# Split load, sum and store of the last graph, and tensor-engine warm-up before the expert phase

A Trainium2 kernel in raw Bass, reviewed for correctness before it was run.

## The reference

~~~python
import numpy as np
import jax
import jax.numpy as jnp
def _softmax(x, axis=-1):
    return jax.nn.softmax(x, axis=axis)
def _gelu(x):
    return jax.nn.gelu(x, approximate=True)
def _silu(x):
    return jax.nn.silu(x)
def _sigmoid(x):
    return jax.nn.sigmoid(x)
def _layernorm(x, axis=-1, eps=1e-05):
    m = jnp.mean(x, axis=axis, keepdims=True)
    v = jnp.var(x, axis=axis, keepdims=True)
    return (x - m) / jnp.sqrt(v + eps)
def _scatter_add(tgt, idx, src, axis=0):
    return tgt.at[idx].add(src)
def _segment_sum(src, seg, n):
    return jax.ops.segment_sum(src, seg, n)
kernel_name = 'mk_adj_ffn_d1_adj_r2_a7053f'
def setup_inputs(seed: int=0):
    np.random.seed(seed)
    _w = jnp.asarray
    def _rec_inputs():
        import jax
        import jax.numpy as jnp
        _gk = jax.random.key(seed)
        x = -0.0005207 + 1.001 * jax.random.normal(jax.random.fold_in(_gk, 1), (16, 512, 128), jnp.float32)
        _a = jax.random.bernoulli(jax.random.fold_in(_gk, 2), 0.0078125, (16, 512, 512))
        adj = _a.astype(jnp.int32)
        return (x, adj)
    x, adj = _rec_inputs()
    def _L0_gnn_setup():
        import jax, jax.numpy as jnp
        import numpy as np
        B, N, F_IN, F_OUT = (1, 4096, 128, 128)
        ALPHA = 0.2
        NEG_INF = -9000000000000000.0
        key = jax.random.key(seed)
        ks = jax.random.split(key, 8)
        feat = jax.random.normal(ks[0], (B, N, F_IN), dtype=jnp.float32)
        adj = jax.random.randint(ks[1], (B, N, N), 0, 2, dtype=jnp.int32)
        s = 1.414 * (6.0 / (F_IN + F_OUT)) ** 0.5
        W = jax.random.uniform(ks[2], (F_IN, F_OUT), minval=-s, maxval=s, dtype=jnp.float32)
        a_1 = jax.random.normal(ks[3], (F_OUT, 1), dtype=jnp.float32) * 0.1
        a_2 = jax.random.normal(ks[4], (F_OUT, 1), dtype=jnp.float32) * 0.1
        a_12 = jax.random.normal(ks[5], (F_OUT, F_OUT), dtype=jnp.float32) * (1.0 / F_OUT ** 0.5)
        W_1 = jax.random.uniform(ks[6], (F_IN, F_OUT), minval=-s, maxval=s, dtype=jnp.float32)
        W_2 = jax.random.uniform(ks[7], (F_IN, F_OUT), minval=-s, maxval=s, dtype=jnp.float32)
        return {'feat': feat, 'adj': adj, 'W': W, 'a_1': a_1, 'a_2': a_2, 'a_12': a_12, 'W_1': W_1, 'W_2': W_2}
    _L0_gnn_all = _L0_gnn_setup()
    _L0_gnn_in = {k: v for k, v in _L0_gnn_all.items() if k in ('W', 'a_1', 'a_2', 'a_12', 'W_1', 'W_2')}
    del _L0_gnn_all
    def _L0_ffn_setup():
        import jax, jax.numpy as jnp
        import numpy as np
        B, S, H, F, E, K = (8, 2048, 128, 256, 16, 2)
        EPS = 1e-05
        key = jax.random.key(seed)
        ks = jax.random.split(key, 9)
        sc = 0.02
        return {'x': jax.random.normal(ks[0], (B, S, H), dtype=jnp.float32), 'gate_w': jax.random.normal(ks[1], (H, E), dtype=jnp.float32) * sc, 'gate_b': jnp.zeros((E,), dtype=jnp.float32), 'w1': jax.random.normal(ks[2], (E, H, F), dtype=jnp.float32) * sc, 'b1': jnp.zeros((E, F), dtype=jnp.float32), 'w2': jax.random.normal(ks[3], (E, F, H), dtype=jnp.float32) * sc, 'b2': jnp.zeros((E, H), dtype=jnp.float32), 'gamma': jnp.ones((H,), dtype=jnp.float32), 'beta': jnp.zeros((H,), dtype=jnp.float32)}
    _L0_ffn_all = _L0_ffn_setup()
    _L0_ffn_in = {k: v for k, v in _L0_ffn_all.items() if k in ('gate_w', 'gate_b', 'w1', 'b1', 'w2', 'b2', 'gamma', 'beta')}
    del _L0_ffn_all
    return {'x': x, 'adj': adj, 'L0_gnn_W': _L0_gnn_in['W'], 'L0_gnn_a_1': _L0_gnn_in['a_1'], 'L0_gnn_a_2': _L0_gnn_in['a_2'], 'L0_gnn_a_12': _L0_gnn_in['a_12'], 'L0_gnn_W_1': _L0_gnn_in['W_1'], 'L0_gnn_W_2': _L0_gnn_in['W_2'], 'L0_ffn_gate_w': _L0_ffn_in['gate_w'], 'L0_ffn_gate_b': _L0_ffn_in['gate_b'], 'L0_ffn_w1': _L0_ffn_in['w1'], 'L0_ffn_b1': _L0_ffn_in['b1'], 'L0_ffn_w2': _L0_ffn_in['w2'], 'L0_ffn_b2': _L0_ffn_in['b2'], 'L0_ffn_gamma': _L0_ffn_in['gamma'], 'L0_ffn_beta': _L0_ffn_in['beta']}
def reference(x, adj, L0_gnn_W, L0_gnn_a_1, L0_gnn_a_2, L0_gnn_a_12, L0_gnn_W_1, L0_gnn_W_2, L0_ffn_gate_w, L0_ffn_gate_b, L0_ffn_w1, L0_ffn_b1, L0_ffn_w2, L0_ffn_b2, L0_ffn_gamma, L0_ffn_beta):
    import jax
    import jax.numpy as jnp
    def _L0_gnn_ref(feat, adj, W, a_1, a_2, a_12, W_1, W_2):
        import jax, jax.numpy as jnp
        import numpy as np
        B, N, F_IN, F_OUT = (1, 4096, 128, 128)
        ALPHA = 0.2
        NEG_INF = -9000000000000000.0
        h = jnp.matmul(feat, W)
        Ax = jnp.matmul(h, a_1)
        Ay = jnp.matmul(h, a_2)
        A_xy = jnp.matmul(jnp.matmul(h, a_12), jnp.swapaxes(h, 1, 2))
        logits = jnp.swapaxes(Ax, 1, 2) + Ay + A_xy
        e = jax.nn.leaky_relu(logits, negative_slope=ALPHA)
        e = jnp.where(adj > 0, e, NEG_INF)
        attention = jax.nn.softmax(e, axis=-1)
        h_prime = jnp.matmul(attention, feat)
        h_out = jnp.matmul(feat, W_1) + jnp.matmul(h_prime, W_2)
        return jax.nn.elu(h_out)
    def _L0_ffn_ref(x, gate_w, gate_b, w1, b1, w2, b2, gamma, beta):
        import jax, jax.numpy as jnp
        import numpy as np
        B, S, H, F, E, K = (8, 2048, 128, 256, 16, 2)
        EPS = 1e-05
        gate_logits = x @ gate_w + gate_b
        topk_vals, topk_idx = jax.lax.top_k(gate_logits, K)
        topk_w = jax.nn.softmax(topk_vals, axis=-1)
        h = jax.nn.relu(jnp.einsum('bsh,ehf->bsef', x, w1) + b1)
        expert_out = jnp.einsum('bsef,efh->bseh', h, w2) + b2
        sel = jnp.take_along_axis(expert_out, topk_idx[:, :, :, None], axis=2)
        moe = jnp.sum(topk_w[..., None] * sel, axis=2)
        y = x + moe
        mu = jnp.mean(y, axis=-1, keepdims=True)
        var = jnp.var(y, axis=-1, keepdims=True)
        return (y - mu) / jnp.sqrt(var + EPS) * gamma + beta
    x = x + _L0_gnn_ref(_layernorm(x, axis=-1), adj, L0_gnn_W, L0_gnn_a_1, L0_gnn_a_2, L0_gnn_a_12, L0_gnn_W_1, L0_gnn_W_2)
    x = x + _L0_ffn_ref(_layernorm(x, axis=-1), L0_ffn_gate_w, L0_ffn_gate_b, L0_ffn_w1, L0_ffn_b1, L0_ffn_w2, L0_ffn_b2, L0_ffn_gamma, L0_ffn_beta)
    return x
_drawn_inputs = setup_inputs
def setup_inputs(seed=0):
    import zlib
    import numpy as np
    out = dict(_drawn_inputs(seed))
    spreads = {'L0_ffn_gate_b': (0.0, 0.334),
     'L0_ffn_b1': (0.0, 0.8),
     'L0_ffn_b2': (0.0, 0.308),
     'L0_ffn_gamma': (1.0, 0.2),
     'L0_ffn_beta': (0.0, 0.1)}
    factors = {'L0_gnn_a_2': 5.115, 'L0_ffn_w1': 4.955, 'L0_ffn_w2': 3.901}
    for name, (base, spread) in spreads.items():
        noise = np.random.default_rng([zlib.crc32(name.encode()), seed]).standard_normal(out[name].shape)
        drawn = base * np.exp(spread * noise) if base else spread * noise
        out[name] = jnp.asarray(drawn.astype(out[name].dtype))
    for name, factor in factors.items():
        out[name] = (out[name] * factor).astype(out[name].dtype)
    return out
~~~

## The kernel before

This version passed the check below.

Parts that the change does not touch are left out, as marked.

~~~python
from contextlib import ExitStack
import concourse.bass as bass
from concourse import mybir
F32 = mybir.dt.float32
BF16 = mybir.dt.bfloat16
I32 = mybir.dt.int32
U32 = mybir.dt.uint32
ALU = mybir.AluOpType
ACT = mybir.ActivationFunctionType
AX_X = mybir.AxisListType.X
P = 128
ALPHA = 0.2
NEG_INF = -9e15
EPS = 1e-5
FAR = 1 << 20
def graph_attention_and_routed_experts(nc, x, adj, W, a_1, a_2, a_12, W_1, W_2, gate_w, gate_b, w1, b1, w2, b2,
                                       gamma, beta, out):
    G, N, D = x.shape
    TPG = N // P
    TILES = G * TPG
    TOK = G * N
    E, _, F = w1.shape
    FC = F // P
    K = 2
    assert D == P and N == 512 and FC == 2 and E == 16
    META = 2
    ROW = D + META
    BIN = TOK + P
    PAD_ROW = E * BIN
    TU = 16
    XS = 16
    WS = 12
    NB = 6
    WF = 8
    XT = TOK * K // P + E
    NT = XT - 1
    XC = 2
    SEG = G * E
    XP = XT // XC
    assert XT % TU == 0
    TURNS = XT // TU
    YB = 6
    VB = 4
    RB = 4
    bins = nc.dram_tensor("expert_bins", (PAD_ROW + P, ROW), F32, kind="Internal").ap()
    results = nc.dram_tensor("expert_results", (TOK * K, D), F32, kind="Internal").ap()
    with ExitStack() as ctx:
        def sb(name, shape, dt=F32):
            return ctx.enter_context(nc.sbuf_tensor(name, shape, dt))
        def sem(name):
            return ctx.enter_context(nc.semaphore(name))
        bank = [ctx.enter_context(nc.psum_tensor(f"bank{i}", [P, 512], F32)) for i in range(8)]
        ident = sb("ident", [P, P])
        ident_bf = sb("ident_bf", [P, P], BF16)
        ones_bf = sb("ones_bf", [P, P], BF16)
        before_bf = sb("before_bf", [P, P], BF16)
        expert_no = sb("expert_no", [P, E])
        bin_start = sb("bin_start", [P, E])
        tile_no = sb("tile_no", [P, XC])
        ones = sb("ones", [P, P])
        half = sb("half", [P, 2 * TPG])
# ... lines 62 to 66 left out
        WT = sb("WT", [P, D])
# ... lines 68 to 89 left out
        with ExitStack() as graph_only:
            adj_sb = graph_only.enter_context(nc.sbuf_tensor("adj_sb", [P, TPG, N], I32))
            no_edge = graph_only.enter_context(nc.sbuf_tensor("no_edge", [P, TPG, N], BF16))
            relu4 = graph_only.enter_context(nc.sbuf_tensor("relu4", [P, 2, N], F32))
            prob = graph_only.enter_context(nc.sbuf_tensor("prob", [P, TPG, N], F32))
        yy = sb("yy", [P, YB, TPG, K * D])
        feat = sb("feat", [P, TPG, D])
        featT = sb("featT", [P, 2, N])
# ... lines 98 to 102 left out
        rinv = sb("rinv", [P, TPG])
        bn = sb("bn", [P, 2 * TPG, 6])
        mv = sb("mv", [P, 2 * TPG, 2])
        var_eps = sb("var_eps", [P, 2 * TPG])
# ... lines 107 to 123 left out
        PADC = 8
# ... lines 125 to 137 left out
        xg = sb("xg", [P, XS, ROW])
        xgT = sb("xgT", [P, NB, P])
        w1_cur = sb("w1_cur", [P, WS, F])
        hidT = sb("hidT", [P, NB, F])
        y = sb("y", [P, XS, D])
        final_mv = sb("final_mv", [P, VB, TPG, 2])
        final_var = sb("final_var", [P, VB, TPG])
        final_rstd = sb("final_rstd", [P, VB, TPG])
        final_root = sb("final_root", [P, VB, TPG])
        final_half = sb("final_half", [P, VB, TPG])
        s_early, s_gnn_w, s_late, s_const = sem("early_made"), sem("gnn_weights_loaded"), sem("late_loaded"), sem("constants_made")
        s_first_w, s_gate_w = sem("first_weights_loaded"), sem("gate_weights_loaded")
# ... lines 150 to 161 left out
        s_qt, s_qt_sb = sem("qT_done"), sem("qT_copied")
        s_logit, s_fshift = sem("logits_done"), sem("feat_shift_made")
        s_hv, s_hv_sb = sem("vh_done"), sem("vh_copied")
        s_s, s_relu, s_em, s_exp = sem("scores_done"), sem("relu_made"), sem("masked_logits_made"), sem("prob_made")
        s_pt, s_pte, s_pto = sem("probT_done"), sem("probT_even_copied"), sem("probT_odd_copied")
        s_pv, s_z, s_e = sem("pv_done"), sem("z_made"), sem("elu_exp_made")
        s_zs = sem("z_steps")
        s_x2t, s_x2t_sb = sem("x2T_done"), sem("x2T_copied")
        s_gate = sem("gate_steps")
        s_member, s_rank, s_slot = sem("member_made"), sem("rank_done"), sem("slots_made")
        s_bin = [sem(f"rows_in_bins_{r}") for r in range(RB)]
        s_tab, s_tab_done, s_pad = sem("table_steps"), sem("table_made"), sem("padding_written")
        s_diag, s_spread = sem("table_diagonals_made"), sem("table_spread")
        s_padrow = sem("pad_tile_written")
        s_xg = [sem(f"tokens_loaded_{u}") for u in range(XS)]
        s_tx, s_xgt = sem("xgT_done"), sem("xgT_copied")
        s_mm1, s_hr = sem("hidden_done"), sem("hidden_relu_made")
        s_w1 = [sem(f"expert_w1_loaded_{u}") for u in range(WS)]
        s_mm2, s_y = sem("expert_out_done"), sem("expert_out_made")
        s_sc = [sem(f"results_scattered_{u}") for u in range(XS)]
        s_gap, s_gexp, s_biased = sem("gap_made"), sem("gate_exp_made"), sem("bias_added")
        s_yy = [sem(f"results_loaded_{u}") for u in range(YB)]
        s_fvar = sem("final_var_made")
        s_sum, s_fs, s_beta = sem("tokens_summed"), sem("final_stats"), sem("beta_added")
        s_centred, s_fmv, s_frs, s_fo = sem("final_centred"), sem("final_mean_var"), sem("final_rstd"), sem("final_made")
        s_root, s_newton = sem("final_root_made"), sem("final_rstd_steps")
        s_out = sem("out_stored")
        s_settled = {name: sem(f"waited_{name}") for name in ("Pool", "DVE")}
        def wait_for(eng, s, value):
            if not isinstance(value, int) or value > 0:
                eng.wait_ge(s, value)
        def settle(eng):
            eng.sem_inc(s_settled[eng.engine.name], 1)
        def tiles_of(array, k):
            return array[:, k * TPG:(k + 1) * TPG] if isinstance(k, int) else array[:, bass.ds(k * TPG, TPG)]
        def xg_of(k):
            return x_sb[:, k * TPG:(k + 1) * TPG, :] if isinstance(k, int) else x_sb[:, bass.ds(k * TPG, TPG), :]
        res_v = results.rearrange("(g i p k) d -> g p i (k d)", g=G, p=P, k=K)
        def load_results(eng, g):
            eng.dma_start(yy[:, g % YB, :, :], res_v[G - 1 - g]).then_inc(s_yy[g % YB], 16)
        def tile_at(array, k, i):
            t = k * TPG + i
            return array[:, bass.ds(t, 1)] if not isinstance(t, int) else array[:, t:t + 1]
        class Steps:
            def __init__(self, eng, s, turn, each, done=0):
                self.eng, self.s, self.turn, self.each, self.n = eng, s, turn, each, done
            def did(self, ins):
                ins.then_inc(self.s, 1)
                self.n += 1
            def wait(self):
                self.eng.wait_ge(self.s, self.turn * self.each + self.n)
            def end(self):
                assert self.n == self.each, (self.n, self.each)
        def turns(body, after=3):
            for k in range(-2, G + after):
# ... lines 217 to 220 left out
        def int_registers(eng, table, at, n, high):
            named[0] += 1
            regs = [eng.alloc_register(f"{table.name}_{named[0]}_{i}") for i in range(n)]
            eng.reg_load(regs, table[0:1, bass.ds(at, n)] if not isinstance(at, int) else table[0:1, at:at + n])
            out = [nc.s_assert_within(eng.snap(r), 0, high, skip_runtime_bounds_check_because="made from counts")
                   for r in regs]
            return out, regs
        class TileNumbers:
            def __init__(self, eng, table, high):
                self.eng, self.table, self.high = eng, table, high
                self.held = {}
            def fetch(self, k):
                if k >= TURNS or k in self.held:
                    return
# ... lines 235 to 239 left out
            def of(self, t):
                self.fetch(t // TU)
                return self.held[t // TU][0][t % TU]
            def ahead(self, t):
                if t % TU == TU // 2:
                    self.fetch(t // TU + 1)
        LAG = 2
        LOAD_AT, SUM_AT, STATS_AT, CENTRE_AT, ROOT_AT, FINAL_AT, STORE_AT = 38, 41, 38, 39, 44, 43, 53
        def graph_at(t, first):
            return (t - first) // 8 if t >= first and (t - first) % 8 == 0 and (t - first) // 8 < G else None
        def not_finished(t):
            done = (t - E - 7) // 8 + 1 if t >= E + 7 else 0
            return (G - done) * TPG * P * K
        def xT_of(t):
            return bank[t % NB][:, 0:P]
        def hidden_of(t, c):
            return bank[t % NB][:, (1 + c) * P:(2 + c) * P]
        def out_psum(t):
            return bank[t % NB][:, 3 * P:3 * P + D]
        def sums_of(g):
            return bank[NB + g % 2][:, :]
        def free_registers(eng, regs):
            for r in regs:
                eng.free_register(r)
        LATE = 5
        GATE_STEPS, SLOT_STEPS = 3, 3
        def bin_wait(eng, g):
            if g >= 0:
                eng.wait_ge(s_bin[g % RB], 16 * K * TPG * (g // RB + 1))
        def load_expert(eng, e, t):
            eng.dma_start(w1_cur[:, t % WS, :], w1[bass.ds(e, 1)].rearrange("a p f -> p (a f)")).then_inc(s_w1[t % WS], 16)
        block = ctx.enter_context(nc.Block())
        @block.sync
        def _(sp):
# ... lines 274 to 277 left out
            def load_x(g):
                sp.dma_start(xg_of(g), x_v[g]).then_inc(s_x[g % 3], 16)
            def load_adj(g):
                wait_for(sp, s_mask, g)
# ... lines 282 to 312 left out
            starts = TileNumbers(sp, first_row_i, PAD_ROW)
            experts = TileNumbers(sp, expert_i, E - 1)
            def load_w1(t):
                wait_for(sp, s_mm1, t - WS + 1)
                load_expert(sp, experts.of(t), t)
            starts.fetch(0)
            experts.fetch(0)
            out_v = out.rearrange("g (i p) d -> g p i d", p=P)
            def store(g):
                sp.wait_ge(s_fo, g + 1)
                sp.dma_start(out_v[g], xg_of(g)).then_inc(s_out, 16)
            def load_sums(g):
                wait_for(sp, s_sum, g - YB + 1)
                load_results(sp, g)
            sp.wait_ge(s_pad, 16 * E)
            for g in range(G - RB, G):
                bin_wait(sp, g)
            for t in range(NT):
                row = starts.of(t)
                wait_for(sp, s_sc[t % XS], 16 * (t // XS))
                sp.dma_start(xg[:, t % XS, :], bins[bass.ds(row, P), :]).then_inc(s_xg[t % XS], 16)
                if t >= WF:
                    load_w1(t)
                if graph_at(t, LOAD_AT) is not None:
                    load_sums(graph_at(t, LOAD_AT))
                if graph_at(t, STORE_AT) is not None:
                    store(graph_at(t, STORE_AT))
                starts.ahead(t)
                experts.ahead(t)
            loaded = (NT - 1 - LOAD_AT) // 8 + 1
            stored = (NT - 1 - STORE_AT) // 8 + 1
            first = NT - XS
            for g in range(loaded, G):
                for t in range(first, 8 * g + E + 7):
                    sp.wait_ge(s_sc[t % XS], 16 * (t // XS + 1))
                first = 8 * g + E + 7
                load_sums(g)
                store(stored + g - loaded)
            for g in range(stored + G - loaded, G):
                store(g)
            sp.wait_ge(s_out, 16 * G)
        @block.gpsimd
        def _(pool):
            nc.gpsimd.memset(ident[:, :], 0.0)
            nc.gpsimd.memset(before_bf[:, :], 1.0)
            nc.gpsimd.memset(ones_bf[:, :], 1.0)
            nc.gpsimd.memset(ones[:, :], 1.0)
            nc.gpsimd.memset(half[:, :], -0.5)
            nc.gpsimd.memset(pad_rows[:, :], 0.0).then_inc(s_early, 1)
            pool.wait_ge(s_early, 1)
            nc.gpsimd.memset(pad_rows[:, D:D + 1].bitcast(U32), FAR)
            nc.gpsimd.affine_select(ident[:, :], ident[:, :], [[-1, P]], ALU.not_equal, 1.0, base=0,
                                    channel_multiplier=1)
            nc.gpsimd.affine_select(before_bf[:, :], before_bf[:, :], [[1, P]], ALU.is_gt, 0.0, base=0,
                                    channel_multiplier=-1).then_inc(s_early, 1)
            pool.wait_ge(s_early, 2)
            nc.gpsimd.tensor_copy(ident_bf[:, :], ident[:, :])
            nc.gpsimd.iota(expert_no[:, :], [[1, E]], base=0, channel_multiplier=0,
                           allow_small_or_imprecise_dtypes=True)
            nc.gpsimd.iota(bin_start[:, :], [[BIN, E]], base=0, channel_multiplier=0,
                           allow_small_or_imprecise_dtypes=True)
            nc.gpsimd.iota(base[:, 0, :], [[BIN, E]], base=0, channel_multiplier=0,
                           allow_small_or_imprecise_dtypes=True)
            nc.gpsimd.iota(tile_no[:, :], [[XP, XC]], base=0, channel_multiplier=1,
                           allow_small_or_imprecise_dtypes=True)
            nc.gpsimd.iota(token2[:, :, :].rearrange("p k (g i) -> p k g i", g=G), [[1, K], [-K * N, G], [K * P, TPG]],
                           base=K * N * (G - 1), channel_multiplier=K).then_inc(s_const, 1)
            def rstds(o, n, made, done):
                pool.wait_ge(made, n)
                settle(pool)
                nc.gpsimd.tensor_scalar(var_eps[:, o:o + TPG], mv[:, o:o + TPG, 1:2].rearrange("p a b -> p (a b)"), EPS,
                                        None, ALU.add).then_inc(s_pow[o // TPG], 1)
                pool.wait_ge(s_pow[o // TPG], n)
                if o == 0:
# ... lines 387 to 389 left out
            def scatter_row(g, i, j):
                r = g % RB
                nc.gpsimd.indirect_dma_start(bins, bass.IndirectOffsetOnAxis(ap=slots[:, r, i, j:j + 1], axis=0),
                                             row_out[:, r, j, i, :], None).then_inc(s_bin[r], 16)
            def after_masked(k, i):
                if has(k, 0):
# ... lines 396 to 434 left out
        def _(act):
# ... lines 436 to 449 left out
            def pt_copy(g, i):
                n = g * TPG + i
                act.wait_ge(s_pt, n + 1)
                wait_for(act, s_pv, n - 1)
                nc.scalar.copy(probT[:, i % 2, :], bank[2 + i % 2][:, :]).then_inc(s_pto if i % 2 else s_pte, 1)
            def relu(k, i):
                act.wait_ge(s_s, k * TPG + i + 1)
# ... lines 457 to 482 left out
            def rows_out(g):
                act.wait_ge(s_x2n, g + 1)
                nc.scalar.copy(row_out[:, g % RB, 1, :, 0:D], row_out[:, g % RB, 0, :, 0:D]).then_inc(s_row_out, 1)
            def features(g):
                act.wait_ge(s_fshift, g + 1)
# ... lines 488 to 545 left out
            def x_copy(t):
                act.wait_ge(s_tx, t + 1)
                wait_for(act, s_mm1, t - NB + 1)
                nc.scalar.copy(xgT[:, t % NB, :], xT_of(t)).then_inc(s_xgt, 1)
            def hidden_relu(t):
                e = experts.of(t)
                act.wait_ge(s_mm1, t + 1)
                wait_for(act, s_mm2, t - NB + 1)
                for c in range(FC):
                    r = nc.scalar.activation(hidT[:, t % NB, c * P:(c + 1) * P], hidden_of(t, c), ACT.Relu,
                                             bias=b1_cols[:, bass.ds(e * FC + c, 1)])
                r.then_inc(s_hr, 1)
            def final_root_of(g):
                act.wait_ge(s_fvar, g + 1)
                nc.scalar.activation(final_root[:, g % VB, :], final_var[:, g % VB, :], ACT.Sqrt).then_inc(s_root, 1)
            act.preload_act_table(ACT.Sqrt)
            for step in range(NT + LAG):
# ... lines 563 to 572 left out
        def _(pe):
# ... lines 574 to 576 left out
            nc.tensor.transpose(bank[0][:, 0:P], W_sb[:, :], ident[:, :])
            nc.tensor.transpose(bank[0][:, P:2 * P], a12_sb[:, :], ident[:, :]).then_inc(s_wt, 1)
            pe.wait_ge(s_wt_sb, 2)
            mm(bank[1][:, 0:D], a12T[:, :], WT[:, :], start=True, stop=True)
# ... lines 581 to 590 left out
            def prob_transposes(g, i):
                pe.wait_ge(s_exp, g * TPG + i + 1)
                wait_for(pe, s_pto if i % 2 else s_pte, g * 2 + i // 2)
                for c in range(TPG):
                    last = nc.tensor.transpose(bank[2 + i % 2][:, c * P:(c + 1) * P], prob[:, i, c * P:(c + 1) * P],
# ... lines 596 to 604 left out
            def values(g, b, i):
                if i == 0:
                    wait_for(pe, s_z, g)
                    pe.wait_ge(s_hv_sb, 2 * g + 2)
                pe.wait_ge(s_pto if i % 2 else s_pte, g * 2 + i // 2 + 1)
                for c in range(TPG):
                    last = mm(bank[6][:, i * P:(i + 1) * P], probT[:, i % 2, c * P:(c + 1) * P], vh[:, b, c, 0:D],
# ... lines 612 to 632 left out
            def rows_transposes(g):
                pe.wait_ge(s_x2n, g + 1)
                wait_for(pe, s_slot, g)
                for c in range(TPG):
                    last = nc.tensor.transpose(bank[7][:, c * P:(c + 1) * P], row_out[:, g % RB, 0, c, 0:D], ident[:, :])
                last.then_inc(s_x2t, 1)
            def logits(g):
# ... lines 640 to 646 left out
            def features_transposes(g):
                pe.wait_ge(s_feat, g + 1)
                wait_for(pe, s_hv_sb, 2 * g - 1)
                for i in range(TPG):
                    last = nc.tensor.transpose(bank[4][:, i * P:(i + 1) * P], feat[:, i, :], ident[:, :])
                last.then_inc(s_ft, 1)
            def queries(g, b):
# ... lines 654 to 673 left out
                    prob_transposes(k - 1, 3)
                    values(k - 1, 1 - b, 0)
                if has(k, 0):
                    scores(k, b, 2)
                if has(k, -1):
                    features_transposes(k + 1)
                if has(k, 3):
                    ranks(k - 3)
                if has(k, 0):
                    scores(k, b, 3)
                if has(k, 1):
                    values(k - 1, 1 - b, 1)
                if has(k, -1):
                    queries(k + 1, 1 - b)
                if has(k, 1):
                    values(k - 1, 1 - b, 2)
                    values(k - 1, 1 - b, 3)
            turns(body)
            pe.wait_ge(s_late, 16 * LATE)
            nc.tensor.transpose(bank[1][:, 0:E * FC], b1_rows[:, :], ident[0:E * FC, 0:E * FC]).then_inc(s_b1, 1)
            pe.wait_ge(s_diag, 1)
            for j in range(2):
                last = mm(bank[0][:, j * XT:(j + 1) * XT], ones[0:XP, :], diag[0:XP, j, :], start=True, stop=True)
            last.then_inc(s_spread, 1)
            pe.wait_ge(s_tab_done, 1)
            pe.wait_ge(s_b1_cols, 1)
            experts = TileNumbers(pe, expert_i, E - 1)
            def x_transpose(t):
                pe.wait_ge(s_xg[t % XS], 16 * (t // XS + 1))
                wait_for(pe, s_y, t - NB + 1)
                nc.tensor.transpose(xT_of(t), xg[:, t % XS, 0:D], ident[:, :]).then_inc(s_tx, 1)
            def first(t):
                pe.wait_ge(s_xgt, t + 1)
                pe.wait_ge(s_w1[t % WS], 16 * (t // WS + 1))
                for c in range(FC):
                    m1 = mm(hidden_of(t, c), w1_cur[:, t % WS, c * P:(c + 1) * P], xgT[:, t % NB, :], start=True, stop=True)
                m1.then_inc(s_mm1, 1)
            def second(t):
                e = experts.of(t)
                pe.wait_ge(s_hr, t + 1)
                for c in range(FC):
                    m2 = mm(out_psum(t), hidT[:, t % NB, c * P:(c + 1) * P],
                            w2_sb[:, bass.ds((e * FC + c) * D, D)], start=(c == 0), stop=(c == FC - 1))
                m2.then_inc(s_mm2, 1)
            def sums(g):
                pe.wait_ge(s_yy[g % YB], 16 * (g // YB + 1))
                wait_for(pe, s_fo, g - 1)
                for j in range(K):
                    last = mm(sums_of(g).rearrange("p (a d) -> p a d", a=TPG), ident[:, :],
                              yy[:, g % YB, :, j * D:(j + 1) * D], start=(j == 0), stop=(j == K - 1))
                last.then_inc(s_sum, 1)
            for step in range(NT + 2 * LAG):
                if 0 <= step - 2 * LAG:
                    second(step - 2 * LAG)
                    experts.ahead(step - 2 * LAG)
                if 0 <= step - LAG < NT:
                    first(step - LAG)
                if step < NT:
                    x_transpose(step)
                if graph_at(step, SUM_AT) is not None:
                    sums(graph_at(step, SUM_AT))
            for g in range((NT + 2 * LAG - 1 - SUM_AT) // 8 + 1, G):
                sums(g)
        @block.vector
        def _(dve):
            V = nc.vector
            def xt(k, i):
                t = k * TPG + i
                return x_sb[:, t, :] if isinstance(t, int) else x_sb[:, bass.ds(t, 1), :].rearrange("p a d -> p (a d)")
            def mask(k):
                dve.wait_ge(s_adj, 16 * (k + 1))
                wait_for(dve, s_s, k * TPG)
                V.tensor_scalar(no_edge[:, :, :], adj_sb[:, :, :], 0.0, NEG_INF, ALU.is_le, ALU.mult).then_inc(s_mask, 1)
            def stats(k, o, s_stats, s_made):
                settle(dve)
                for i in range(TPG):
                    last = V.bn_stats(bn[:, o + i, :], xt(k, i))
                last.then_inc(s_stats, 1)
                dve.wait_ge(s_stats, k + 1)
                settle(dve)
                for i in range(TPG):
                    last = V.bn_aggr(mv[:, o + i, :], bn[:, o + i, :])
                last.then_inc(s_made, 1)
            V.memset(mv[:, :, :], 1.0).then_inc(s_bn, 1)
            dve.wait_ge(s_bn, 1)
            def scores(k, i):
                dve.wait_ge(s_relu, k * TPG + i + 1)
                wait_for(dve, s_pt, (k - 1) * TPG + i + 1)
                settle(dve)
                V.tensor_tensor_reduce(prob[:, i, :], bank[i % 2][:, :], relu4[:, i % 2, :], -ALPHA, 3e38,
                                       ALU.add, ALU.min, row_min[:, i:i + 1]).then_inc(s_em, 1)
            def pt_copy(g, i):
                n = g * TPG + i
# ... lines 767 to 769 left out
            def elu_parts(g, b):
# ... lines 771 to 774 left out
                for i in range(TPG):
                    last = V.scalar_tensor_tensor(out=z[:, i, :], in0=bank[6][:, i * P:(i + 1) * P],
                                                  scalar=rinv[:, i:i + 1], in1=vh[:, b, i, D:2 * D], op0=ALU.mult,
                                                  op1=ALU.add)
                last.then_inc(s_z, 1)
            def elu_sum(g):
                zs = Steps(dve, s_zs, g, 3, 1)
                dve.wait_ge(s_z, g + 1)
                zs.did(V.scalar_tensor_tensor(out=xg_of(g), in0=z[:, :, :], scalar=0.0, in1=xg_of(g),
                                              op0=ALU.max, op1=ALU.add))
                dve.wait_ge(s_e, g + 1)
                zs.wait()
                zs.did(V.scalar_tensor_tensor(out=xg_of(g), in0=z_exp[:, :, :], scalar=1.0, in1=xg_of(g),
                                              op0=ALU.min, op1=ALU.add))
                zs.wait()
                zs.end()
            def feature_shift(g):
                dve.wait_ge(s_rs1, g + 1)
                wait_for(dve, s_feat, g)
                V.scalar_tensor_tensor(out=feat_shift[:, :], in0=mv[:, 0:TPG, 0:1].rearrange("p a b -> p (a b)"), scalar=-1.0,
                                       in1=rstd[:, 0:TPG], op0=ALU.mult, op1=ALU.mult).then_inc(s_fshift, 1)
            def rows(g):
                dve.wait_ge(s_rs2, g + 1)
                bin_wait(dve, g - RB)
                for i in range(TPG):
                    last = V.tensor_scalar(row_out[:, g % RB, 0, i, 0:D], xt(g, i), mv[:, TPG + i, 0:1],
                                           rstd[:, TPG + i:TPG + i + 1], ALU.subtract, ALU.mult)
                last.then_inc(s_x2n, 1)
            def query_weights():
                dve.wait_ge(s_wt_sb, 5)
                dve.wait_ge(s_wt, 3)
                V.tensor_reduce(M_rows[:, 0:1], bank[2][:, 0:D], AX_X, ALU.add).then_inc(s_M, 1)
                dve.wait_ge(s_M, 1)
                V.tensor_scalar(M_rows[:, 1:2], M_rows[:, 0:1], u2[:, 0:1], -1.0 / D, ALU.subtract, ALU.mult).then_inc(s_M, 1)
                dve.wait_ge(s_M, 2)
                V.tensor_scalar(M_sb[:, :], bank[2][:, 0:D], M_rows[:, 1:2], None, ALU.add).then_inc(s_M, 1)
            def query_bias():
                dve.wait_ge(s_wt, 4)
                V.scalar_tensor_tensor(out=u1[:, :], in0=bank[1][:, 2 * D:2 * D + 1], scalar=-1.0 / D, in1=u1[:, :],
                                       op0=ALU.mult, op1=ALU.add).then_inc(s_u1, 1)
                V.scalar_tensor_tensor(out=W21[:, :], in0=bank[3][:, 0:2 * D], scalar=-1.0 / D, in1=W21[:, :],
                                       op0=ALU.mult, op1=ALU.add).then_inc(s_W21, 1)
                dve.wait_ge(s_wt, 5)
                dve.wait_ge(s_u1, 1)
# ... lines 819 to 861 left out
            def gate(g):
# ... lines 863 to 886 left out
                oh = onehot[:, :, :].rearrange("p (a k) e -> p a k e", k=K)
                V.tensor_tensor(member[:, :, :], oh[:, :, 0, :], oh[:, :, 1, :], ALU.add).then_inc(s_member, 1)
                s.end()
            def slot(g):
# ... lines 891 to 908 left out
                with nc.allow_low_precision(reason="summed in float32; row numbers are whole"):
                    V.tensor_reduce(slots[:, r, :, :].rearrange("p a k -> p (a k)"), picked[:, :, :], AX_X,
                                    ALU.add).then_inc(s_slot, 1)
                s.end()
            dve.wait_ge(s_const, 1)
# ... lines 914 to 919 left out
            def add_beta(g):
                V.scalar_tensor_tensor(out=xg_of(g), in0=xg_of(g), scalar=-1.0,
                                       in1=beta_all[:, :].rearrange("p (a d) -> p a d", a=1).to_broadcast((P, TPG, D)),
                                       op0=ALU.add, op1=ALU.add).then_inc(s_beta, 1)
            tb = Steps(dve, s_tab, 0, 999)
            dve.wait_ge(s_b1, 1)
# ... lines 926 to 968 left out
            for j in range(2):
                for c in range(XC):
                    last = V.tensor_scalar(diag[0:XP, j, c * XP:(c + 1) * XP], ident[0:XP, 0:XP], col[0:XP, 2 + j, c:c + 1],
                                           None, ALU.mult)
            last.then_inc(s_diag, 1)
            dve.wait_ge(s_spread, 1)
# ... lines 975 to 980 left out
            dve.wait_ge(s_tab_done, 1)
            experts = TileNumbers(dve, expert_i, E - 1)
            def out_of(t):
                e, v = experts.of(t), t % XS
                dve.wait_ge(s_mm2, t + 1)
                V.tensor_tensor(out_psum(t), out_psum(t), b2_all[:, bass.ds(e * D, D)], ALU.add).then_inc(s_biased, 1)
                wait_for(dve, s_sc[v], 16 * (t // XS))
                dve.wait_ge(s_biased, t + 1)
                V.scalar_tensor_tensor(out=y[:, v, :], in0=out_psum(t), scalar=xg[:, v, D + 1:D + 2], in1=xg[:, v, 0:D],
                                       op0=ALU.mult, op1=ALU.add).then_inc(s_y, 1)
            def final_stats(g):
                dve.wait_ge(s_sum, g + 1)
                for i in range(TPG):
                    r = V.bn_stats(bn[:, i, :], sums_of(g)[:, i * P:(i + 1) * P])
                r.then_inc(s_fs, 1)
            def final_variance(g):
                dve.wait_ge(s_fs, g + 1)
                for i in range(TPG):
                    r = V.bn_aggr(final_mv[:, g % VB, i, :], bn[:, i, :])
                r.then_inc(s_fmv, 1)
            def variance_eps(g):
                dve.wait_ge(s_fmv, g + 1)
                V.tensor_scalar(final_var[:, g % VB, :], final_mv[:, g % VB, :, 1:2].rearrange("p a b -> p (a b)"), K * K * EPS,
                                None, ALU.add).then_inc(s_fvar, 1)
            def centre(g):
                for i in range(TPG):
                    o = sums_of(g)[:, i * P:(i + 1) * P]
                    r = V.scalar_tensor_tensor(out=o, in0=o, scalar=final_mv[:, g % VB, i, 0:1], in1=gamma_all[:, :],
                                               op0=ALU.subtract, op1=ALU.mult)
                r.then_inc(s_centred, 1)
            def final_sum(g):
                dve.wait_ge(s_frs, g + 1)
                dve.wait_ge(s_centred, g + 1)
                for i in range(TPG):
                    r = V.scalar_tensor_tensor(out=xt(g, i), in0=sums_of(g)[:, i * P:(i + 1) * P],
                                               scalar=final_rstd[:, g % VB, i:i + 1], in1=xt(g, i), op0=ALU.mult, op1=ALU.add)
                r.then_inc(s_fo, 1)
            def final_newton(g):
                n = Steps(dve, s_newton, g, 3)
                v = g % VB
                dve.wait_ge(s_root, g + 1)
                n.did(V.reciprocal(final_rstd[:, v, :], final_root[:, v, :]))
                n.wait()
                n.did(V.scalar_tensor_tensor(out=final_half[:, v, :], in0=final_rstd[:, v, :], scalar=-0.5,
                                             in1=final_rstd[:, v, :], op0=ALU.mult, op1=ALU.mult))
                n.wait()
                n.did(V.tensor_tensor(final_half[:, v, :], final_half[:, v, :], final_var[:, v, :], ALU.mult))
                n.wait()
                V.scalar_tensor_tensor(out=final_rstd[:, v, :], in0=final_half[:, v, :], scalar=1.5,
                                       in1=final_rstd[:, v, :], op0=ALU.add, op1=ALU.mult).then_inc(s_frs, 1)
                n.end()
            dve.wait_ge(s_beta, G)
            for t in range(NT):
                out_of(t)
                experts.ahead(t)
                if graph_at(t, STATS_AT) is not None:
                    final_stats(graph_at(t, STATS_AT))
                    final_variance(graph_at(t, STATS_AT))
                    variance_eps(graph_at(t, STATS_AT))
                if graph_at(t, CENTRE_AT) is not None:
                    centre(graph_at(t, CENTRE_AT))
                if graph_at(t, FINAL_AT) is not None:
                    final_newton(graph_at(t, FINAL_AT))
                    final_sum(graph_at(t, FINAL_AT))
            begun = (NT - 1 - STATS_AT) // 8 + 1
            centred = (NT - 1 - CENTRE_AT) // 8 + 1
            ended = (NT - 1 - FINAL_AT) // 8 + 1
            for g in range(ended, G):
                if g >= begun:
                    final_stats(g)
                    final_variance(g)
                    variance_eps(g)
                if g >= centred:
                    centre(g)
                final_newton(g)
                final_sum(g)
_INS = ["x", "adj", "L0_gnn_W", "L0_gnn_a_1", "L0_gnn_a_2", "L0_gnn_a_12", "L0_gnn_W_1", "L0_gnn_W_2", "L0_ffn_gate_w",
        "L0_ffn_gate_b", "L0_ffn_w1", "L0_ffn_b1", "L0_ffn_w2", "L0_ffn_b2", "L0_ffn_gamma", "L0_ffn_beta"]
def kernel(**inputs):
    import numpy as _np
    import concourse.bacc as _bacc
    from concourse import mybir as _mybir
    from concourse.bass_utils import run_bass_kernel_spmd as _run
    nc = _bacc.Bacc("TRN2", target_bir_lowering=False, num_devices=1)
    arrays, args = {}, []
    for name in _INS:
        a = _np.ascontiguousarray(inputs[name])
        arrays[f"in_{name}_dram"] = a
        args.append(nc.dram_tensor(f"in_{name}_dram", a.shape, _mybir.dt.from_np(a.dtype), kind="ExternalInput").ap())
    out = nc.dram_tensor("out_0_dram", arrays["in_x_dram"].shape, _mybir.dt.float32, kind="ExternalOutput").ap()
    graph_attention_and_routed_experts(nc, *args, out)
    r = _run(nc, [arrays], core_ids=[0])
    return r.results[0]["out_0_dram"]
~~~

## The change

The change shortens the tail of the kernel. The last graph's expert results are loaded in two halves, added on the vector engine instead of through identity matmuls, and stored in two halves as soon as each half of the final sum is ready. It also keeps the tensor engine busy before the first expert tile: while the last graph's rows are still being scattered to the bins, 40 throwaway transposes run so that the expert matmuls start on a warm clock. The first block of expert numbers is fetched into registers ahead of that.

~~~diff
--- before.py
+++ after.py
@@ -30,8 +30,9 @@
     TU = 16
     XS = 16
     WS = 12
     NB = 6
+    WARM = 40
     WF = 8
     XT = TOK * K // P + E
     NT = XT - 1
     XC = 2
@@ -185,8 +186,9 @@
         s_sum, s_fs, s_beta = sem("tokens_summed"), sem("final_stats"), sem("beta_added")
         s_centred, s_fmv, s_frs, s_fo = sem("final_centred"), sem("final_mean_var"), sem("final_rstd"), sem("final_made")
         s_root, s_newton = sem("final_root_made"), sem("final_rstd_steps")
         s_out = sem("out_stored")
+        s_yy_late, s_half_out = sem("late_results_loaded"), sem("last_half_made")
         s_settled = {name: sem(f"waited_{name}") for name in ("Pool", "DVE")}
         def wait_for(eng, s, value):
             if not isinstance(value, int) or value > 0:
                 eng.wait_ge(s, value)
@@ -345,13 +347,22 @@
             for g in range(loaded, G):
                 for t in range(first, 8 * g + E + 7):
                     sp.wait_ge(s_sc[t % XS], 16 * (t // XS + 1))
                 first = 8 * g + E + 7
-                load_sums(g)
-                store(stored + g - loaded)
-            for g in range(stored + G - loaded, G):
+                if g < G - 1:
+                    load_sums(g)
+                    store(stored + g - loaded)
+            b = (G - 1) % YB
+            wait_for(sp, s_sum, G - YB)
+            sp.dma_start(yy[:, b, 0:2, :], res_v[0][:, 0:2, :]).then_inc(s_yy[b], 16)
+            sp.dma_start(yy[:, b, 2:4, :], res_v[0][:, 2:4, :]).then_inc(s_yy_late, 16)
+            for g in range(stored + G - 1 - loaded, G - 1):
                 store(g)
-            sp.wait_ge(s_out, 16 * G)
+            for h in range(2):
+                sp.wait_ge(s_half_out, h + 1)
+                sp.dma_start(out_v[G - 1][:, 2 * h:2 * h + 2, :],
+                             xg_of(G - 1)[:, 2 * h:2 * h + 2, :]).then_inc(s_out, 16)
+            sp.wait_ge(s_out, 16 * (G + 1))
         @block.gpsimd
         def _(pool):
             nc.gpsimd.memset(ident[:, :], 0.0)
             nc.gpsimd.memset(before_bf[:, :], 1.0)
@@ -697,8 +708,13 @@
             last.then_inc(s_spread, 1)
             pe.wait_ge(s_tab_done, 1)
             pe.wait_ge(s_b1_cols, 1)
             experts = TileNumbers(pe, expert_i, E - 1)
+            experts.fetch(0)
+            r = (G - 1) % RB
+            pe.wait_ge(s_bin[r], 16 * K * TPG * ((G - 1) // RB) + 16 * 3)
+            for n in range(WARM):
+                nc.tensor.transpose(bank[NB - 1][:, 0:P], ident[:, :], ident[:, :])
             def x_transpose(t):
                 pe.wait_ge(s_xg[t % XS], 16 * (t // XS + 1))
                 wait_for(pe, s_y, t - NB + 1)
                 nc.tensor.transpose(xT_of(t), xg[:, t % XS, 0:D], ident[:, :]).then_inc(s_tx, 1)
@@ -731,9 +747,9 @@
                 if step < NT:
                     x_transpose(step)
                 if graph_at(step, SUM_AT) is not None:
                     sums(graph_at(step, SUM_AT))
-            for g in range((NT + 2 * LAG - 1 - SUM_AT) // 8 + 1, G):
+            for g in range((NT + 2 * LAG - 1 - SUM_AT) // 8 + 1, G - 1):
                 sums(g)
         @block.vector
         def _(dve):
             V = nc.vector
@@ -1041,20 +1057,51 @@
                     centre(graph_at(t, CENTRE_AT))
                 if graph_at(t, FINAL_AT) is not None:
                     final_newton(graph_at(t, FINAL_AT))
                     final_sum(graph_at(t, FINAL_AT))
+            def last_stats():
+                g = G - 1
+                b = g % YB
+                dve.wait_ge(s_fo, g)
+                for h in range(2):
+                    if h == 0:
+                        dve.wait_ge(s_yy[b], 16 * (g // YB + 1))
+                    else:
+                        dve.wait_ge(s_yy_late, 16)
+                    V.tensor_tensor(sums_of(g)[:, 2 * h * P:(2 * h + 2) * P].rearrange("p (a d) -> p a d", a=2),
+                                    yy[:, b, 2 * h:2 * h + 2, 0:D], yy[:, b, 2 * h:2 * h + 2, D:2 * D],
+                                    ALU.add).then_inc(s_sum, 1)
+                    dve.wait_ge(s_sum, g + 1 + h)
+                    for i in range(2 * h, 2 * h + 2):
+                        r = V.bn_stats(bn[:, i, :], sums_of(g)[:, i * P:(i + 1) * P])
+                r.then_inc(s_fs, 1)
+            def last_sum():
+                g = G - 1
+                dve.wait_ge(s_frs, g + 1)
+                dve.wait_ge(s_centred, g + 1)
+                for i in range(TPG):
+                    r = V.scalar_tensor_tensor(out=xt(g, i), in0=sums_of(g)[:, i * P:(i + 1) * P],
+                                               scalar=final_rstd[:, g % VB, i:i + 1], in1=xt(g, i), op0=ALU.mult, op1=ALU.add)
+                    if i % 2:
+                        r.then_inc(s_half_out, 1)
             begun = (NT - 1 - STATS_AT) // 8 + 1
             centred = (NT - 1 - CENTRE_AT) // 8 + 1
             ended = (NT - 1 - FINAL_AT) // 8 + 1
-            for g in range(ended, G):
+            for g in range(ended, G - 1):
                 if g >= begun:
                     final_stats(g)
                     final_variance(g)
                     variance_eps(g)
                 if g >= centred:
                     centre(g)
                 final_newton(g)
                 final_sum(g)
+            last_stats()
+            final_variance(G - 1)
+            variance_eps(G - 1)
+            centre(G - 1)
+            final_newton(G - 1)
+            last_sum()
 _INS = ["x", "adj", "L0_gnn_W", "L0_gnn_a_1", "L0_gnn_a_2", "L0_gnn_a_12", "L0_gnn_W_1", "L0_gnn_W_2", "L0_ffn_gate_w",
         "L0_ffn_gate_b", "L0_ffn_w1", "L0_ffn_b1", "L0_ffn_w2", "L0_ffn_b2", "L0_ffn_gamma", "L0_ffn_beta"]
 def kernel(**inputs):
     import numpy as _np
~~~

## The check

The check is the build for the chip, then a run in the instruction-level simulator with its race detector on. The run must end, and the outputs must be finite and agree with the reference within bounds. The ways it can end:

A. it passes
B. a data race: two accesses to the same memory (SBUF, PSUM or DRAM) that nothing orders, a PSUM bank conflict among them
C. a semaphore race: a wait that different increments can meet, or an increment or clear that is not ordered with a wait and can change what the wait sees
D. deadlock or hang: instructions wait on each other for ever, whether the build finds the cycle, the simulator stops, or the run times out
E. NaN or inf turns up in an output or on the way
F. wrong values: finite, but they differ from the reference by more than the check allows
G. a read of memory that was never written or still holds another tile's data, or an access out of bounds
H. the build refuses the kernel: no space, an operand or instruction that the hardware rules do not allow, or a check of the builder such as low-precision accumulation
I. the chip stops the program with an error

## The review, before the run

**Tail trip counts.** NT = 143, so `loaded` = 14 and `stored` = 12. For g = 14, SP runs `load_sums(14)` and `store(12)`. For g = 15 it only waits for the scatters of tiles 135..142. It then issues the two half loads, stores 13 and 14, and the two half stores. That makes 15 + 2 = 17 increments of 16 on `s_out`, which matches `16 * (G + 1)`. No remaining wait needs `s_fo` to reach 16.

**`yy` slot reuse.** b = 15 % 6 = 3, last read by `sums(9)`. `wait_for(sp, s_sum, G - YB)` waits for 10, which covers it. `s_yy[3]` gets 16 from each of graphs 3, 9 and 15, so the vector engine's wait for 48 is exact. The second half has its own `s_yy_late`, so neither half load can satisfy the other's wait.

**DRAM results.** `res_v[0]` is the last graph's block, because loads use `G - 1 - g`. All scatter waits precede both loads.

**Bank 7.** `sums_of(15)` is bank 7, last used for graph 13. `dve.wait_ge(s_fo, g)` waits for 15, so graphs 13 and 14 are finished. PE now ends at `sums(14)`, which is in bank 6. The add has two SBUF inputs, both starting at partition 0, and an fp32 PSUM output.

**`s_sum` from two engines.** PE makes increments 1..15. The vector engine makes 16 and 17 after `s_fo` >= 15, and `final_sum(14)` itself follows `s_sum` >= 15. These are ordered.

**`s_fs`, `s_fmv`, `s_fvar`, `s_centred`, `s_frs`.** Each gets one increment for graph 15 and reaches 16. ACT's root depends only on `s_fvar`. `bn` is rewritten after the wait on `s_fmv` in `variance_eps(14)`.

**Half stores.** `s_half_out` rises after i = 1 and i = 3. SP reads columns 0:2 while the vector engine writes 2:4, which are disjoint bytes.

**Warm-up target.** The transposes write `bank[5][:, 0:P]` from `ident`. The visible waits suggest that banks 4 and 5 held the value features. PE passed `s_hv_sb` >= 32 in `values(15, ...)`, then `s_diag` and `s_tab_done`. The next writer is `x_transpose(5)`, also on PE. There is no reader and no accumulation. `experts.fetch(0)` comes after `s_tab_done`, and `second(0)` finds it already held.

**Warm-up gate: least trusted.** The line is `pe.wait_ge(s_bin[r], 16 * K * TPG * ((G - 1) // RB) + 16 * 3)`. Here r = 3 and the value is 128 * 3 + 48 = 432.

Graphs 3, 7 and 11 bring `s_bin[3]` to 384. That level is settled, because `rows(15)` waits through `bin_wait(dve, g - RB)`. Graph 15 then issues eight `indirect_dma_start` calls in `scatter_row`, each adding 16 to the same semaphore, up to 512. No visible wait separates one from the next.

The value 432 is therefore a partial count over up to eight DMAs in flight. Any three of them could meet it, or engine increments from more than three. The Trainium skill's page "DMA: Bandwidth & Descriptors" says DMAs on one queue are not ordered in completion, and asks for one semaphore per in-flight slot.

Elsewhere the visible code follows that rule. `bin_wait` asks for full multiples of 128, `s_pad` and `s_out` are waited at their totals, and `s_x`, `s_xg`, `s_w1`, `s_sc` and `s_yy` rotate per slot. This is the only visible intermediate wait on a group of concurrent DMAs.

No data depends on this wait, so values stay correct and 432 is always reached. A detector that requires each wait to have a determined set of increments would still reject it. It would pass if the detector treats the Pool queue as first-in first-out or checks only memory accesses.

**Numerics.** An fp32 vector add replaces an identity matmul sum, so no loss is expected.

Chances: A 0.30, B 0.05, C 0.58, D 0.02, E 0.005, F 0.01, G 0.01, H 0.02, I 0.005.

Forecast: C.

## The result

The version failed with a semaphore race.

~~~text
SemaphoreRace: PE (I-9365) waits for semaphore $160 rows_in_bins_3 >= 432, which can be met by Pool (I-3173) (incremented it to 400), Pool (I-3176) (incremented it to 416), Pool (I-3179) (incremented it to 432) and also by Pool (I-3188) (incremented it to 480), Pool (I-3191) (incremented it to 496), Pool (I-3194) (incremented it to 512): on hardware the wait may pass after either.
~~~

## The repair

A later version passed the same check. Against the failing version:

~~~diff
--- before.py
+++ after.py
@@ -25,19 +25,19 @@
     assert D == P and N == 512 and FC == 2 and E == 16
     META = 2
     ROW = D + META
     BIN = TOK + P
     PAD_ROW = E * BIN
     TU = 16
     XS = 16
     WS = 12
     NB = 6
-    WARM = 40
+    WARM = 72
     WF = 8
     XT = TOK * K // P + E
     NT = XT - 1
     XC = 2
     SEG = G * E
     XP = XT // XC
     assert XT % TU == 0
     TURNS = XT // TU
     YB = 6
@@ -704,20 +704,19 @@
             nc.tensor.transpose(bank[1][:, 0:E * FC], b1_rows[:, :], ident[0:E * FC, 0:E * FC]).then_inc(s_b1, 1)
             pe.wait_ge(s_diag, 1)
             for j in range(2):
                 last = mm(bank[0][:, j * XT:(j + 1) * XT], ones[0:XP, :], diag[0:XP, j, :], start=True, stop=True)
             last.then_inc(s_spread, 1)
             pe.wait_ge(s_tab_done, 1)
             pe.wait_ge(s_b1_cols, 1)
             experts = TileNumbers(pe, expert_i, E - 1)
             experts.fetch(0)
-            r = (G - 1) % RB
-            pe.wait_ge(s_bin[r], 16 * K * TPG * ((G - 1) // RB) + 16 * 3)
+            bin_wait(pe, G - 2)
             for n in range(WARM):
                 nc.tensor.transpose(bank[NB - 1][:, 0:P], ident[:, :], ident[:, :])
             def x_transpose(t):
                 pe.wait_ge(s_xg[t % XS], 16 * (t // XS + 1))
                 wait_for(pe, s_y, t - NB + 1)
                 nc.tensor.transpose(xT_of(t), xg[:, t % XS, 0:D], ident[:, :]).then_inc(s_tx, 1)
             def first(t):
                 pe.wait_ge(s_xgt, t + 1)
                 pe.wait_ge(s_w1[t % WS], 16 * (t // WS + 1))
~~~

## Which parts matter

Each of these was run through the same check:

- only the part of the repair at lines 34 to 34 (from `WARM = 40`) of the failing version: failed with a semaphore race, as before
- only the part of the repair at lines 713 to 714 (from `r = (G - 1) % RB`) of the failing version: passed the check

## Why

The fault is in two lines on the tensor engine: `r = (G - 1) % RB` and `pe.wait_ge(s_bin[r], 16 * K * TPG * ((G - 1) // RB) + 16 * 3)`. With G = 16, RB = 4, K = 2 and TPG = 4, r is 3 and the value is 128 * 3 + 48 = 432. That is the tool's `rows_in_bins_3 >= 432`.

`s_bin[3]` counts scatters. Each `scatter_row` issues one `indirect_dma_start` that ends in `.then_inc(s_bin[r], 16)`, and a graph has K * TPG = 8 of them, worth 128. Graphs 3, 7 and 11 bring the semaphore to 384. That level is settled before graph 15 adds to it: `rows(15)` runs `bin_wait(dve, g - RB)`, which waits for 128 * (11 // 4 + 1) = 384 before the rows are rewritten.

Graph 15 then adds 16 eight times: 400, 416, 432, 448, 464, 480, 496, 512. The wait asks for 48 of those 128. It reads as if the first three scatters issued were the first three to finish. No printed line makes one scatter wait for the one before it, and the tool found no such order either.

The message gives two sets that each supply the missing 48. One is the increments to 400, 416 and 432, which are the first three of graph 15. The other is those to 480, 496 and 512, which are the last three. The totals in brackets are in issue order; completion may come in another. Since different increments can meet the wait, the detector reports a semaphore race.

The repair replaces both lines with `bin_wait(pe, G - 2)`. For g = 14 this waits on `s_bin[2]` for 128 * (14 // 4 + 1) = 512. Graphs 2, 6, 10 and 14 give four times 128 = 512, and no later graph uses that semaphore. Every increment is needed, so only one set can meet the wait, in whatever order the scatters finish. This cures the race rather than hiding it. It also moves the warm-up's starting point: past the earlier waits on `s_tab_done` and `s_b1_cols`, the transposes now wait for graph 14's rows to have all landed, not for part of graph 15's.

The runs of the parts decide the rest. The wait lines alone passed. The change from `WARM = 40` to `WARM = 72` alone failed as before. The transpose count therefore has nothing to do with the race; the larger count fits an earlier starting point, but no timing is shown.

The run with only the wait changed keeps the split loads, the vector add with its increments of `s_sum`, the half stores and the transposes into `bank[NB - 1]`. Since it passed, none of these is at fault under this check.

The evidence does not settle whether dropping the wait would also pass (not run), nor whether either form of the warm-up saves time.

## On a chip

The count is ambiguous on a chip too: the Trainium skill's page "DMA: Bandwidth & Descriptors" says that a DMA's engines finish independently and that an intermediate semaphore value does not tell which bytes have landed. Here the harm would be small, because the printed code uses the wait only to time throwaway transposes that precede the expert tiles; they might start earlier or later, and no result depends on that. The judgement on harm rests on reading the code, and no chip run is shown.

## The review in hindsight

The review was right, and the deciding step was working out the warm-up gate as 128 * 3 + 48 = 432 and setting it against graph 15's eight increments up to 512. It first closed the level of 384 with `bin_wait(dve, g - RB)`, which left exactly the open group that the tool reported. Its sentence "Any three of them could meet it" is what the message says with its two sets of three.

It also noted that every other visible wait on such a group asks for a full total or uses a semaphore per slot, which marked this line as the odd one out. It kept the absence of a data dependence apart from the question of whether the wait is determined, and so did not excuse the race as harmless. Its clearing of the split tail and of the warm-up's target bank agrees with the run that changed only the wait and passed.

The 0.30 on a pass rested on the detector perhaps treating the Pool queue as first in, first out, or checking only memory accesses. The skill page on DMA gives no ground for that order, and the message shows that the detector judges waits too. Nothing printed shows a step of the review to be wrong.

## What to carry to other kernels

When a change adds a wait on a semaphore that several DMAs increment, count the increments that can be outstanding at that point and compare them with the amount the wait still lacks. If the wait needs only some of them and nothing orders their completion, different increments can meet it; wait for the full total of all the DMAs that may have been issued on that semaphore by then, or give the DMA of interest its own semaphore. This holds even when the wait only paces work that no result depends on, because the detector judges the wait itself.
